# A change to a kernel

A Trainium2 kernel in raw Bass. Each change is traced through the code before it is run; then its result is given, and at the end why.

## The inputs

From the reference program:

~~~python
kernel_name = 'mk_vit_tower_d2_tok_img768_r4_1c9512'
~~~

The reference program's inputs, by name, type and shape:

~~~text
x: float32 [16, 3, 96, 96]
L0_tok_W_proj: float32 [192, 768]
L0_tok_b_proj: float32 [192]
L0_attn_gamma: float32 [192]
L0_attn_beta: float32 [192]
L0_attn_w_qkv: float32 [192, 2304]
L0_attn_w_out: float32 [768, 192]
L0_attn_b_out: float32 [192]
L0_ffn_w_in: float32 [1024, 192]
L0_ffn_g_in: float32 [192]
L0_ffn_w_out: float32 [192, 512]
L0_ffn_g_out: float32 [512]
L1_attn_qkv_weight: float32 [576, 192]
L1_attn_q_bias: float32 [192]
L1_attn_v_bias: float32 [192]
L1_attn_proj_weight: float32 [192, 192]
L1_attn_proj_bias: float32 [192]
L1_attn_ttt_lr_weight: float32 [12, 1, 192]
L1_attn_ttt_lr_bias: float32 [12, 1]
L1_attn_ttt_norm_weight: float32 [12, 16]
L1_attn_ttt_norm_bias: float32 [12, 16]
L1_attn_W1: float32 [12, 16, 16]
L1_attn_b1: float32 [12, 1, 16]
L1_ffn_gate_w: float32 [8, 192]
L1_ffn_w13: float32 [8, 1024, 192]
L1_ffn_w2: float32 [8, 192, 512]
L1_ffn_norm_w: float32 [8, 192]
~~~

## The kernel

This version passes the check below. Parts that the changes do not touch are left out, as marked.

~~~python
import math
from contextlib import ExitStack
import numpy as np
import concourse.bass as bass
from concourse import mybir
F32, BF16, F16, U32 = mybir.dt.float32, mybir.dt.bfloat16, mybir.dt.float16, mybir.dt.uint32
ALU, ACT, AX = mybir.AluOpType, mybir.ActivationFunctionType, mybir.AxisListType
B, NP, D = 16, 36, 192
T = B * NP
CPP = 768
KC = CPP // 128
NT = -(-T // 128)
HF = D // 2
AH, AD = 12, 64
HP = AH // 2
PAIRS = B // 2
FH = 512
TH, TD = 12, 16
G3 = 3
TT = -(-B // G3)
TR = G3 * NP
E, CAP = 8, int(math.ceil(1.25 * 2 * T / 8))
SH = CAP // 2
PARTS = ((0, 0), (0, 1), (1, 0))
MAGIC = 12582912.0
ROWS = {}
# ... lines 27 to 31 left out
NROW = _at
def rows_of(i):
    return min(128, T - 128 * i)
def tower(nc, d, out):
    ctx = ExitStack()
    with ctx:
        def sb(name, shape, dt=F32):
            return ctx.enter_context(nc.sbuf_tensor(name, shape, dt))
        def sem(name):
            return ctx.enter_context(nc.semaphore(name))
        bank = [ctx.enter_context(nc.psum_tensor(f"bank{i}", [128, 512], F32)) for i in range(8)]
        v_scr = nc.dram_tensor("v_scratch", (T, AH * 2 * AD), F16).ap()
        V_W, K_W, WQKV_W = B * HP * 128, HP * B * 72, 2 * 3 * AH * AD
# ... lines 45 to 54 left out
        w13p, w2p = [], []
# ... lines 56 to 84 left out
        P = carve(at, 3, 432)
        P16 = carve(at, 2, 2, 432, dt=F16)
        PT = carve(at, 2, 2, 768, rows=72, dt=F16)
# ... lines 88 to 96 left out
        CZ = carve(at, TT, 2 * D + TH, rows=TR)
        XH = carve(at, TT, D, rows=TR)
        GG = carve(at, TT, D, rows=TR)
        o_sq = at[0]
        SQ = carve(at, TT, D, rows=TR)
# ... lines 102 to 105 left out
        KM_N, PAD = 2 * G3 * 2 * (HF + 1), 32
        KM_W = (KM_N + PAD) // 2
# ... lines 108 to 114 left out
        W_N = 2 * 2 * G3 * HF
# ... lines 116 to 119 left out
        def weight_parts(n, rows=HF):
            nonlocal o_w7
            v = arenaK[0:rows, o_w7:o_w7 + 2 * n].bitcast(F16).rearrange("p (x j n) -> p x j n", x=2, j=2)
            o_w7 += 2 * n
            return v
# ... lines 125 to 153 left out
        def row(name, r=128):
            o, n = ROWS[name]
            return rows[0:r, o:o + n]
# ... lines 157 to 167 left out
        stage_a, stage2 = sb("stage_a", [128, 4 * FH]), sb("stage2", [128, 4, D])
        stage13 = stage_a[0:HF, :].rearrange("p (j n) -> p j n", j=2)
# ... lines 170 to 194 left out
        kw = sb("kw", [128, NT])
        free = [sem(f"bank{i}_evacuated") for i in range(8)]
        full = [sem(f"bank{i}_filled") for i in range(8)]
        dve_s, act_s, pool_s = sem("dve_step"), sem("act_step"), sem("pool_step")
        ln_arg, ln_pow, ln_x = sem("ln_arg"), sem("ln_pow"), sem("ln_x")
        ld = {}
        def loaded(name):
            if name not in ld:
                ld[name] = sem(f"loaded_{name}")
            return ld[name]
        zeroed, idb_made = sem("zeroed"), sem("identity_bf16")
        v_stored, vbd_loaded = sem("v_stored"), [sem(f"v_of_pair{p}_loaded") for p in range(PAIRS)]
        exped, rinved, normed, hbias = sem("exped"), sem("rinved"), sem("normed"), sem("hbias")
        x_round, q_ready, yg_done, sq_done, arg2, pow2, y_round, yi_done = (sem(n) for n in (
            "xi_rounded", "xi_quantised", "y_times_g", "ysq_done", "y_arg", "y_pow", "y_rounded", "yi_quantised"))
        wq_part, wq_sum, wq_done = sem("weight_sums"), sem("weights_rounded"), sem("weights_quantised")
        bdw1_done = sem("bdw1_done")
        split_hi, split_lo = sem("expert_hi"), sem("expert_lo")
        x_hi, x_lo, wv_hi, wv_lo, wqk_hi, wqk_lo, wo_hi, wo_lo = (sem(n) for n in (
            "patch_hi", "patch_lo", "wv_hi", "wv_lo", "wqk_hi", "wqk_lo", "wo_hi", "wo_lo"))
        xn_hi, xn_lo, q_hi, k_hi, v_hi, p_hi, p_lo, ao_hi = (sem(n) for n in (
            "xn_hi", "xn_lo", "q_hi", "k_hi", "v_hi", "p_hi", "p_lo", "ao_hi"))
        tt_sq, tt_var, tt_sqrt, tt_sig, tt_g, tt_ghi, tt_glo = (sem(n) for n in (
            "ttt_square", "ttt_var", "ttt_sqrt", "ttt_sigmoid", "ttt_grad", "ttt_grad_hi", "ttt_grad_lo"))
        tw_hi, tw_lo, x1_hi, k1_hi, km_hi, km_lo, q1_hi = (sem(n) for n in (
            "ttt_weight_hi", "ttt_weight_lo", "ttt_x_hi", "ttt_k_hi", "ttt_k_masked_hi", "ttt_k_masked_lo", "ttt_q_hi"))
        w_hi, w_lo, z_copied, sq_lo, e_done, o_done, o_hi, o_lo = (sem(n) for n in (
            "ttt_w_hi", "ttt_w_lo", "ttt_z_copied", "ttt_zsq_lo", "ttt_rstd_spread",
            "ttt_out", "ttt_out_hi", "ttt_out_lo"))
        mk_done, pos_done, lam, ex1, cw_done, xs_f, xs_hi, xs_done = (sem(n) for n in (
            "mask_done", "pos_done", "logit_gap", "gap_exp", "cw_done", "xs_scaled", "xs_hi", "xs_lo"))
        oh_done, oht_done, z_done, acth, act_done, yp_done, moe_combined = (sem(n) for n in (
            "onehot", "onehotT", "z_split", "act_hi", "act_lo", "y_split", "moe_combined"))
        fin, stored = sem("output_ready"), sem("output_stored")
        use, count = {}, [0] * 8
        ring = [0, list(range(8))]
        def plan(*key, at=None):
            if at is None:
                at = ring[1][ring[0] % len(ring[1])]
                ring[0] += 1
            use[key] = (at, count[at])
            count[at] += 1
# ... lines 237 to 243 left out
        for hp in range(HP):
# ... lines 245 to 248 left out
            for n in range(2):
                plan("q", hp, n)
        for s in range(PAIRS + 3):
            if s < PAIRS:
                plan("S", s)
# ... lines 254 to 262 left out
        FFN_ORDER = [("xiT", 0), ("xiT", 1), ("xiT", 2), ("gate", 0), ("gate", 1), ("xiT", 3), ("xiT", 4)] + [
# ... lines 264 to 311 left out
        def at_bank(*key):
            return bank[use[key][0]]
        def claim(eng, *key):
            b, n = use[key]
            if n:
                eng.wait_ge(free[b], n)
            return bank[b]
        def wait_full(eng, *key):
            b, n = use[key]
            eng.wait_ge(full[b], n + 1)
            return bank[b]
        def wait_evac(eng, *key):
            b, n = use[key]
            eng.wait_ge(free[b], n + 1)
        def fills(ins, *key):
            ins.then_inc(full[use[key][0]], 1)
        def frees(ins, *key):
            ins.then_inc(free[use[key][0]], 1)
        class Steps:
            def __init__(self, eng, s):
                self.eng, self.s, self.n = eng, s, 0
            def do(self, ins):
                ins.then_inc(self.s, 1)
                self.n += 1
            def settle(self):
                if self.n:
                    self.eng.wait_ge(self.s, self.n)
            def then(self, ins):
                self.do(ins)
                self.settle()
        def split_high(act, e):
            if e == 0:
                wait_full(act, "PV", PAIRS - 1)
            act.wait_ge(loaded("e13"), 16 * (e + 1))
            act.wait_ge(loaded("e2"), 16 * (e + 1))
            nc.scalar.activation(w13p[e][:, 0], stage13, ACT.Copy).then_inc(split_hi, 1)
            nc.scalar.activation(w2p[e][:, 0], stage2[:], ACT.Copy).then_inc(split_hi, 1)
        def split_low(pool, e):
            pool.wait_ge(split_hi, 2 * e + 2)
            nc.gpsimd.tensor_tensor(w13p[e][:, 1], stage13, w13p[e][:, 0], ALU.subtract).then_inc(split_lo, 1)
            nc.gpsimd.tensor_tensor(w2p[e][:, 1], stage2[:], w2p[e][:, 0], ALU.subtract).then_inc(split_lo, 1)
        block = ctx.enter_context(nc.Block())
        @block.sync
        def _(sp):
            def load(dst, name, src=None):
                sp.dma_start(dst, d[name] if src is None else src).then_inc(loaded(name), 16)
            for k in range(KC):
                sp.dma_start(xraw[:, k, :], d["xT"][:, k, :]).then_inc(loaded(f"x{k}"), 16)
                sp.dma_start(wpraw[:, k, :], d["wpT"][:, k, :]).then_inc(loaded(f"x{k}"), 16)
            load(rows[:], "rows", d["rows"].partition_broadcast(128))
            load(idf[:], "idf")
            load(cols[:], "cols")
            load(idh[:], "idh")
            for name, o in (("wv", 2 * AH * AD), ("wk", AH * AD), ("wq", 0)):
                load(wqkvraw[:, :, o:o + AH * AD], name, d["wqkv"][:, :, o:o + AH * AD])
            load(stage13, "w_in")
            load(stage2[:], "w_out2")
            for name, t in [("tri", tri), ("iota", iota), ("iota8", iota8), ("slot", slot),
                            ("bmask", bmask), ("hsel", hsel), ("bd", bd), ("nw", nw), ("wvT", wb[:, :, D:2 * D]),
                            ("wkn", wkn), ("w1s", w1s), ("wpj", wpj), ("gateT", gateT)]:
                load(t if name == "wvT" else t[:], name)
            load(wa[:], "wa")
            load(wb[:, :, 2 * D:], "lrT")
            for i in range(NT):
                r = rows_of(i)
                wait_evac(sp, "v", i, 0)
                wait_evac(sp, "v", i, 1)
                sp.dma_start(v_scr[128 * i:128 * i + r, :], v_sb[0:r, i].rearrange("p h c x -> p (h c x)")).then_inc(v_stored, 16)
            sp.wait_ge(v_stored, 16 * NT)
            sp.wait_ge(zeroed, 2)
            src = v_scr.rearrange("(b k) (h y n) -> y k b h n", k=NP, h=HP, y=2)
            for b in range(B):
                for y_ in range(2):
                    sp.dma_start(Vbd[NP * y_:NP * y_ + NP, b, :, y_].rearrange("p h c x -> p h (c x)"),
                                 src[y_, :, b]).then_inc(vbd_loaded[b // 2], 16)
            sp.wait_ge(wq_done, 2)
            load(woraw, "woT")
            for e in range(E):
                if e == 0:
                    sp.wait_ge(wo_lo, 1)
                if e:
                    sp.wait_ge(split_lo, 2 * e)
                    sp.wait_ge(split_hi, 2 * e)
                sp.dma_start(stage13, d["w13"][:, e]).then_inc(loaded("e13"), 16)
                sp.dma_start(stage2[:], d["w2"][:, e]).then_inc(loaded("e2"), 16)
            for i in range(NT):
                r = rows_of(i)
                sp.wait_ge(fin, i + 1)
                sp.dma_start(out[128 * i:128 * i + r, :], h[0:r, i, :]).then_inc(stored, 16)
            sp.wait_ge(stored, 16 * NT)
        @block.tensor
        def _(pe):
            mm, tr = nc.tensor.matmul, nc.tensor.transpose
            for i in range(NT):
# ... lines 406 to 416 left out
            def x_transposed(key, ln, tiles=range(NT)):
                pe.wait_ge(loaded("idf"), 16)
                for i in tiles:
                    r = rows_of(i)
                    bk = claim(pe, key, i)
                    pe.wait_ge(ln_x, NT * ln + i + 1)
                    for j in range(2):
                        ins = tr(bk[0:HF, 128 * j:128 * j + r], xc[0:r, i, HF * j:HF * j + HF], idf[0:r, 0:r])
                    fills(ins, key, i)
# ... lines 426 to 458 left out
            def output_projection(i):
                pe.wait_ge(wo_lo, 1)
                r = rows_of(i)
                wait_evac(pe, "PV", min(PAIRS - 1, (128 * (i + 1) - 1) // 72))
                bk = claim(pe, "wo", i)
                for hp in range(HP):
                    for n, (a_, w_) in enumerate(PARTS):
                        ins = mm(bk[0:r, 0:D], aoT[:, a_, hp, 128 * i:128 * i + r], woT[:, w_, hp, :],
                                 start=hp + n == 0, stop=hp == HP - 1 and n == 2)
                fills(ins, "wo", i)
# ... lines 469 to 503 left out
            def xi_transposed(i):
                r = rows_of(i)
                bk = claim(pe, "xiT", i)
                pe.wait_ge(q_ready, i + 1)
                bv = bk[0:HF, :].bitcast(BF16)
                for j in range(2):
                    ins = tr(bv[:, 128 * j:128 * j + r], xi[0:r, i, HF * j:HF * j + HF], idb[0:r, 0:r])
                fills(ins, "xiT", i)
            def gate_up(i):
                r = rows_of(i)
                pe.wait_ge(wq_done, 2)
                wait_evac(pe, "xiT", i)
                for key, o in (("gate", FH), ("up", 0)):
                    bk = claim(pe, key, i)
                    for j in range(2):
                        ins = mm(bk[0:r, :], xiT[:, j, 128 * i:128 * i + r], wiq[:, j, o:o + FH], start=j == 0, stop=j == 1)
                    fills(ins, key, i)
# ... lines 521 to 629 left out
            def logits(i):
                r = rows_of(i)
                wait_evac(pe, "x2T", i)
                bk = at_bank("logits")
                for j in range(2):
                    ins = mm(bk[0:r, E * i:E * i + E], xnT[:, j, 128 * i:128 * i + r], gateT[:, j, :], start=j == 0, stop=j == 1)
                if i == NT - 1:
                    fills(ins, "logits")
# ... lines 638 to 676 left out
                                     oh[0:r, e % 2, i, :], start=i == 0 and x == 0, stop=i == NT - 1 and x == 1)
                for s in range(2):
                    for i in range(NT):
                        r = rows_of(i)
                        ins = mm(bk[0:SH, 2 * CAP + 2 * s:2 * CAP + 2 * s + 2], oh[0:r, e % 2, i, SH * s:SH * s + SH],
                                 cwp[0:r, i, e, :], start=i == 0, stop=i == NT - 1)
                fills(ins, "z", e)
            def up_gate(e):
                pe.wait_ge(z_done, e + 1)
                pe.wait_ge(split_hi, 2 * e + 2)
                pe.wait_ge(split_lo, 2 * e + 2)
                for rnd in range(2):
                    for key, o in (("g", 0), ("u", FH)):
                        bk = claim(pe, key, e, rnd)
                        for m in range(2):
                            f = o + 128 * (2 * rnd + m)
                            n = 0
                            for wx, zx in ((0, 0), (0, 1), (1, 0)):
                                for j in range(2):
                                    ins = mm(bk[:, CAP * m:CAP * m + CAP], w13p[e][:, wx, j, f:f + 128], zp[:, zx, j, :],
                                             start=n == 0, stop=n == 5)
                                    n += 1
                        fills(ins, key, e, rnd)
            def down(e):
                pe.wait_ge(act_done, e + 1)
                bk = claim(pe, "y", e)
                for s in range(2):
                    n = 0
                    for m in range(4):
                        for wx, ax in ((0, 0), (0, 1), (1, 0)):
                            ins = mm(bk[0:SH, D * s:D * s + D], actp[:, ax, m, SH * s:SH * s + SH], w2p[e][:, wx, m, :],
                                     start=n == 0, stop=n == 11)
                            n += 1
                fills(ins, "y", e)
# ... lines 711 to 734 left out
        def _(dve):
            st_ = Steps(dve, dve_s)
            v = nc.vector
            def stats(i, A, c, second=None):
                r = rows_of(i)
                st_.then(v.bn_stats(st[0:r, i, :], h[0:r, i, :]))
                st_.then(v.bn_aggr(mv[0:r, i, :], st[0:r, i, :]))
                if second:
                    st_.do(v.tensor_scalar(arg[0:r, NT + i:NT + i + 1], mv[0:r, i, 1:2], *second, ALU.mult, ALU.add))
                v.tensor_scalar(arg[0:r, i:i + 1], mv[0:r, i, 1:2], A, c, ALU.mult, ALU.add).then_inc(ln_arg, 1)
            def normalise(n, i, last=True):
                r = rows_of(i)
                dve.wait_ge(ln_pow, n)
                ins = v.tensor_scalar(xc[0:r, i, :], h[0:r, i, :], mv[0:r, i, 0:1], rs[0:r, i:i + 1], ALU.subtract, ALU.mult)
                if last:
                    ins.then_inc(ln_x, 1)
                return ins
# ... lines 752 to 773 left out
            dve.wait_ge(loaded("w_out2"), 16)
            v.tensor_reduce(wsum[0:HF, 0:1], stage13[:, :, :], AX.XY, ALU.add, apply_absolute_value=True).then_inc(wq_part, 1)
            v.tensor_reduce(wsum[:, 1:2], stage2[:, :, :], AX.XY, ALU.add, apply_absolute_value=True).then_inc(wq_part, 1)
            for i in range(NT):
                r = rows_of(i)
# ... lines 779 to 792 left out
            for hp in range(HP):
                if hp == 2:
                    st_.then(v.tensor_scalar(stage2[:], stage2[:], sw[:, 1:2], 1.0, ALU.mult, ALU.min))
                    v.tensor_scalar(stage2[:], stage2[:], -1.0, MAGIC, ALU.max, ALU.add).then_inc(wq_sum, 1)
                if hp == 3:
                    st_.then(v.tensor_scalar(stage13[:], stage13[:], sw[0:HF, 0:1], 1.0, ALU.mult, ALU.min))
                if hp == 4:
                    v.tensor_scalar(stage13[:], stage13[:], -1.0, MAGIC, ALU.max, ALU.add).then_inc(wq_sum, 1)
                for n in range(2):
                    bk = wait_full(dve, "k", hp, n)
# ... lines 803 to 845 left out
            def residual(i):
                r = rows_of(i)
                bk = wait_full(dve, "wo", i)
                frees(v.tensor_tensor(h[0:r, i, :], bk[0:r, 0:D], h[0:r, i, :], ALU.add), "wo", i)
                wait_evac(dve, "wo", i)
                stats(i, 1.0 + 1e-6, 1e-11)
            dve.wait_ge(hbias, 1)
            for s in range(PAIRS + 3):
# ... lines 854 to 875 left out
                if 0 <= p < PAIRS:
                    bk = wait_full(dve, "PT", p, 1)
                    if p >= 2:
                        wait_full(dve, "PV", p - 2)
                    frees(v.tensor_copy(PT[:, p % 2, 1, :], bk[0:72, :].bitcast(F16)[:, 0:768]), "PT", p, 1)
                p = s - 3
                if 0 <= p < PAIRS:
                    bk = wait_full(dve, "PV", p)
                    dve.wait_ge(ao_hi, p + 1)
                    o = slice(72 * p, 72 * p + 72)
# ... lines 886 to 966 left out
            def heads(ap, n):
                return ap[:, n * NH3:(n + 1) * NH3]
            def flat(x, n):
                return x[:, 3 * n:3 * n + 3, :].rearrange("p t (h c) -> p (t h) c", c=TD)
            def bc(ap):
                return ap.unsqueeze(2).broadcast_to([TR, NH3, TD])
# ... lines 973 to 989 left out
            def linear(n):
                for t in range(3 * n, 3 * n + 3):
                    bk = wait_full(dve, "B", t)
                    frees(v.tensor_tensor(CZ[:, t, :], bk[0:TR, 0:2 * D + TH], rowb[:, :], ALU.add), "B", t)
                for t in range(3 * n, 3 * n + 3):
                    bk = wait_full(dve, "A", t)
                    dve.wait_ge(k1_hi, t + 1)
                    if t >= 3:
                        dve.wait_ge(km_lo, t - 2)
                    frees(v.tensor_tensor(K16[:, t % 3, 1, :], bk[0:TR, 0:D], K16[:, t % 3, 0, :], ALU.subtract), "A", t)
            def w_step(t):
                for j in range(2):
                    bk = wait_full(dve, "gW", t, j)
                    if t >= 2 and j == 0:
                        dve.wait_ge(w_lo, t - 1)
                    frees(v.tensor_tensor(Wt[:, t % 2, j, :].rearrange("p (g n) -> p g n", g=G3),
                                          bk[0:HF + 1, 0:G3 * HF].rearrange("p (g n) -> p g n", g=G3),
                                          bd[:, :].unsqueeze(1).broadcast_to([HF + 1, G3, HF]), ALU.mult), "gW", t, j)
            def q_low():
                for jo in range(2):
                    for m in range(2):
                        bk = wait_full(dve, "Q", jo, m)
                        dve.wait_ge(q1_hi, 2 * jo + m + 1)
                        o = slice(288 * m, 288 * m + 288)
                        frees(v.scalar_tensor_tensor(out=q16[0:HF, 1, jo, o], in0=bk[0:HF, 0:288], scalar=cols[:, 8 + jo:9 + jo],
                                                     in1=q16[0:HF, 0, jo, o], op0=ALU.add, op1=ALU.subtract), "Q", jo, m)
            def rstd_spread(n):
                wait_evac(dve, "var", 3 * n + 2)
                r_ = rstd(n, 2 + n + 1)
                e_ = E16[:, 3 * n:3 * n + 3]
                rb = r_.rearrange("p (t h) -> p t h", h=TH).unsqueeze(3).broadcast_to([TR, 3, TH, TD])
                st_.then(v.tensor_copy(e_[:, :, 0, :].rearrange("p t (h c) -> p t h c", c=TD), rb))
                v.tensor_tensor(e_[:, :, 1, :].rearrange("p t (h c) -> p t h c", c=TD), rb,
                                e_[:, :, 0, :].rearrange("p t (h c) -> p t h c", c=TD), ALU.subtract).then_inc(e_done, 1)
# ... lines 1024 to 1097 left out
            for i in range(NT):
                r = rows_of(i)
                bk = wait_full(dve, "proj", i)
                frees(v.tensor_tensor(h[0:r, i, :], bk[0:r, 0:D], h[0:r, i, :], ALU.add), "proj", i)
                wait_evac(dve, "proj", i)
                stats(i, 1.0, 1e-5, (1.0 + 0.25e-6, 0.25e-11))
                if i >= 1:
# ... lines 1105 to 1163 left out
            def onehots(e):
                if e >= 2:
                    wait_full(dve, "z", e - 2)
                for i in range(NT):
                    r = rows_of(i)
                    ins = v.tensor_scalar(oh[0:r, e % 2, i, :], iota[0:r, :], posf[0:r, i, e:e + 1], None, ALU.is_equal)
                    if i < NT - 1:
                        st_.do(ins)
                ins.then_inc(oh_done, 1)
            def onehots_t(e):
                wait_evac(dve, "posb", e, 0)
                wait_evac(dve, "posb", e, 1)
                if e >= 2:
                    dve.wait_ge(moe_combined, e - 1)
                st_.do(v.tensor_scalar(ohT[:, e % 2, 0, :], posb[:, :], slot[:, 0:1], None, ALU.is_equal))
                v.tensor_scalar(ohT[:, e % 2, 1, :], posb[:, :], slot[:, 1:2], None, ALU.is_equal).then_inc(oht_done, 1)
            def z_split(e):
                wait_evac(dve, "z", e)
                if e >= 1:
                    wait_full(dve, "u", e - 1, 1)
                st_.then(v.tensor_copy(zp[:, 0], zf[:, :, :]))
                v.tensor_tensor(zp[:, 1], zf[:, :, :], zp[:, 0], ALU.subtract).then_inc(z_done, 1)
                st_.then(v.tensor_tensor(cws[:, e % 2, :], cwx[:, e % 2, :, 0], cwx[:, e % 2, :, 1], ALU.add))
# ... lines 1187 to 1229 left out
        def _(act):
            st_ = Steps(act, act_s)
            a = nc.scalar.activation
            def table(function):
                act.wait_ge(pool_s, 1)
                st_.then(a(warm[:, :], half_[:, 0:1], function, scale=-1.0))
# ... lines 1236 to 1262 left out
            for hp in range(HP):
                if hp == 4:
                    act.wait_ge(wq_sum, 1)
                    a(w2q[:], stage2[:], ACT.Identity, bias=nmagic[:, 0:1]).then_inc(wq_done, 1)
                for n in range(2):
                    bk = wait_full(act, "k", hp, n)
# ... lines 1269 to 1273 left out
                for n in range(2):
                    bk = wait_full(act, "q", hp, n)
                    a(qT[:, 0, hp, 288 * n:288 * n + 288], bk[:, 0:288], ACT.Copy, scale=AD ** -0.5).then_inc(q_hi, 1)
            act.wait_ge(wq_sum, 2)
            a(wiq[:], stage13[:], ACT.Identity, bias=nmagic[0:HF, 0:1]).then_inc(wq_done, 1)
            for s in range(PAIRS + 3):
                if s < PAIRS:
                    wait_evac(act, "S", s)
                    a(P[:, s % 3, :], P[:, s % 3, :], ACT.Exp).then_inc(exped, 1)
                p = s - 2
                if 0 <= p < PAIRS:
                    if p >= 2:
                        wait_full(act, "PV", p - 2)
                    bk = wait_full(act, "PT", p, 0)
                    frees(a(PT[:, p % 2, 0, :], bk[0:72, :].bitcast(F16)[:, 0:768], ACT.Copy), "PT", p, 0)
                p = s - 1
                if 0 <= p < PAIRS:
                    act.wait_ge(normed, p + 1)
                    if p >= 2:
                        wait_full(act, "PT", p - 2, 0)
                    a(P16[:, p % 2, 0, :], P[:, p % 3, :], ACT.Copy).then_inc(p_hi, 1)
                p = s - 3
                if 0 <= p < PAIRS:
                    bk = wait_full(act, "PV", p)
                    a(aoT[:, 0, :, 72 * p:72 * p + 72], bk[:, 0:432].rearrange("p (h q) -> p h q", h=HP),
                      ACT.Copy).then_inc(ao_hi, 1)
                if s == 4:
                    act.wait_ge(loaded("woT"), 16)
                    a(woT[:, 0], woraw, ACT.Copy).then_inc(wo_hi, 1)
            split_high(act, 0)
            table(ACT.Silu)
            for name in ("wa", "wpj"):
                act.wait_ge(loaded(name), 16)
            a(wa16[:, 0], wa[:, :, :], ACT.Copy).then_inc(tw_hi, 1)
            a(wpj16[:, 0], wpj[:, :, :], ACT.Copy).then_inc(tw_hi, 1)
            def xi_quantised(tiles):
                for i in tiles:
                    r = rows_of(i)
                    act.wait_ge(x_round, i + 1)
                    a(xi[0:r, i, :], xc[0:r, i, :], ACT.Identity, bias=nmagic[0:r, 0:1]).then_inc(q_ready, 1)
                for i in tiles:
                    r = rows_of(i)
                    bk = wait_full(act, "xiT", i)
                    frees(a(xiT[:, :, 128 * i:128 * i + r],
                            bk[0:HF, :].bitcast(BF16)[:, 0:256].rearrange("p (j n) -> p j n", j=2)[:, :, 0:r], ACT.Copy), "xiT", i)
            xi_quantised(range(3))
            for s in range(NT + 3):
                if s < NT:
                    i, r = s, rows_of(s)
                    bk = wait_full(act, "gate", i)
                    frees(a(sg[0:r, i % 4, :], bk[0:r, :], ACT.Silu, scale=c1[0:r, i:i + 1]), "gate", i)
                if s == 0:
                    xi_quantised(range(3, NT))
# ... lines 1327 to 1357 left out
            def k_high(t):
                bk = wait_full(act, "A", t)
                if t >= 3:
                    act.wait_ge(km_hi, t - 2)
                a(K16[:, t % 3, 0, :], bk[0:TR, 0:D], ACT.Copy).then_inc(k1_hi, 1)
            def z_square(n):
                wait_evac(act, "B", 3 * n + 2)
                a(SQ[:, 3 * n:3 * n + 3, :], CZ[:, 3 * n:3 * n + 3, D:2 * D], ACT.Square).then_inc(tt_sq, 1)
            def rates(n):
                a(sig[:, 3 * n:3 * n + 3, :], CZ[:, 3 * n:3 * n + 3, 2 * D:], ACT.Sigmoid).then_inc(tt_sig, 1)
            def roots(k):
                n = k % 2
                if k < 2:
                    act.wait_ge(tt_var, k + 1)
                else:
                    for t in range(3 * n, 3 * n + 3):
                        wait_evac(act, "var", t)
                a(hv[1][:, n * 36:n * 36 + 36], hv[0][:, n * 36:n * 36 + 36], ACT.Sqrt).then_inc(tt_sqrt, 1)
            def gradient_high(n):
                act.wait_ge(tt_g, n + 1)
                a(G16[:, 3 * n:3 * n + 3, 0, :], GG[:, 3 * n:3 * n + 3, :], ACT.Copy).then_inc(tt_ghi, 1)
            table(ACT.Sqrt)
            z_square(0)
            for t in range(3):
                k_high(t)
            roots(0)
            rates(0)
            table(ACT.Sqrt)
            split_high(act, 1)
            for t in range(3, 6):
                k_high(t)
            gradient_high(0)
            z_square(1)
            act.wait_ge(zeroed, 5)
            for j in range(2):
                for n in range(2):
                    bk = wait_full(act, "Q", j, n)
                    a(q16[0:HF, 0, j, 288 * n:288 * n + 288], bk[0:HF, 0:288], ACT.Identity, bias=cols[:, 8 + j:9 + j])
# ... lines 1396 to 1400 left out
            def w_high(t):
                wait_evac(act, "gW", t, 0)
                wait_evac(act, "gW", t, 1)
                if t >= 2:
                    wait_full(act, "Z", t - 2)
                a(W16[t % 2][:, 0], Wt[:, t % 2], ACT.Copy).then_inc(w_hi, 1)
            def z_high(u):
                bk = wait_full(act, "Z", u)
                z = bk[0:HF, 0:2 * TR]
                a(zT[:, u], z.rearrange("p (j n) -> p j n", j=2), ACT.Copy).then_inc(z_copied, 1)
                if u >= 2:
                    wait_full(act, "var", u - 2)
                frees(a(sq16[:, u % 2, 0, :], z, ACT.Square), "Z", u)
            w_high(0)
            w_high(1)
            split_high(act, 2)
            gradient_high(1)
            for t in range(2, TT + 2):
                if t < TT:
                    w_high(t)
                z_high(t - 2)
                if t == 6:
                    roots(2)
            roots(3)
            table(ACT.Exp)
            split_high(act, 3)
            for n in range(2):
                act.wait_ge(o_done, n + 1)
                for j in range(2):
                    c = slice(3 * TR * n, 3 * TR * (n + 1))
                    ins = a(xnp[:, 0, j, c].rearrange("p (t n) -> p t n", t=3), zT[:, 3 * n:3 * n + 3, j, :], ACT.Copy)
                    if j == 0:
                        st_.do(ins)
                ins.then_inc(o_hi, 1)
            for i in range(NT):
                r = rows_of(i)
                bk = wait_full(act, "x2T", i)
                if i == 0:
                    wait_full(act, "proj", NT - 1)
                frees(a(xnT[:, :, 128 * i:128 * i + r], bk[0:HF, 0:256].rearrange("p (j n) -> p j n", j=2)[:, :, 0:r],
                        ACT.Copy), "x2T", i)
            for i in range(NT):
                r = rows_of(i)
                act.wait_ge(xs_f, i + 1)
                a(xsp[0:r, 0, i, :], xs[0:r, i, :], ACT.Copy).then_inc(xs_hi, 1)
            act.wait_ge(lam, 1)
            a(wts[:, :, 1], wts[:, :, 0], ACT.Exp).then_inc(ex1, 1)
            table(ACT.Silu)
            split_high(act, 4)
            for s in range(E):
                if s >= 1:
                    act.wait_ge(oht_done, s)
                for c in range(2):
                    bk = wait_full(act, "posb", s, c)
                    n = (384, T - 384)[c]
                    frees(a(posb[:, 384 * c:384 * c + n], bk[0:SH, 0:n], ACT.Copy), "posb", s, c)
                bk = wait_full(act, "z", s)
                if s >= 1:
                    act.wait_ge(z_done, s)
                if s >= 2:
                    act.wait_ge(yp_done, s - 1)
                for j in range(2):
                    st_.do(a(zf[:, j, :], bk[0:HF, CAP * j:CAP * j + CAP], ACT.Copy, scale=nw[:, j, s:s + 1]))
                frees(a(cwx[:, s % 2], bk[0:SH, 2 * CAP:2 * CAP + 4].rearrange("p (s x) -> p s x", s=2), ACT.Copy), "z", s)
                if s in (1, 3, 5):
                    split_high(act, 5 + s // 2)
                for rnd in range(2):
                    bk = wait_full(act, "g", s, rnd)
                    if s >= 1:
                        wait_evac(act, "u", s - 1, rnd)
                    frees(a(sgm[:, rnd, :], bk[:, 0:2 * CAP], ACT.Silu), "g", s, rnd)
                wait_evac(act, "u", s, 0)
                wait_evac(act, "u", s, 1)
                if s >= 1:
                    wait_full(act, "y", s - 1)
                a(actp[:, 0], actf[:, :, :], ACT.Copy).then_inc(acth, 1)
        @block.gpsimd
        def _(pool):
            st_ = Steps(pool, pool_s)
            g = nc.gpsimd
            g.memset(half_[:], -0.5).then_inc(pool_s, 1)
            st_.n += 1
# ... lines 1483 to 1489 left out
            def power(sem_in, n, i, o, sem_out):
                r = rows_of(i)
                pool.wait_ge(sem_in, n)
                g.tensor_tensor(rs[0:r, o + i:o + i + 1], arg[0:r, o + i:o + i + 1], half_[0:r, 0:1], ALU.pow).then_inc(sem_out, 1)
            def weight_low(n, w, w16):
                pool.wait_ge(tw_hi, n + 1)
                g.tensor_tensor(w16[:, 1], w[:, :, :], w16[:, 0], ALU.subtract).then_inc(tw_lo, 1)
            for i in range(NT):
                power(ln_arg, i + 1, i, 0, ln_pow)
            for n in range(2):
                pool.wait_ge(wqk_hi, n + 1)
                o = slice(768 - 768 * n, 1536 - 768 * n)
                g.tensor_tensor(wqkv[:, 1, :, o], wqkvraw[:, :, o], wqkv[:, 0, :, o], ALU.subtract).then_inc(wqk_lo, 1)
            pool.wait_ge(wqk_lo, 2)
            pool.wait_ge(wv_lo, 1)
            wait_full(pool, "embed", NT - 1)
            g.memset(arenaV[0:72, :], 0.0).then_inc(zeroed, 1)
            pool.wait_ge(ln_x, NT)
            pool.wait_ge(loaded("rows"), 16)
            for i in range(NT):
                r = rows_of(i)
                ins = g.tensor_tensor(h[0:r, i, :], h[0:r, i, :], row("b_out", r), ALU.add)
                if i < NT - 1:
                    st_.do(ins)
            ins.then_inc(hbias, 1)
            for p in range(PAIRS):
                pool.wait_ge(rinved, p + 1)
                pv = P[:, p % 3, :].rearrange("p (h k) -> p h k", k=NP)
                g.tensor_tensor(pv, pv, ri[:, p % 2, :].unsqueeze(2).broadcast_to([128, AH, NP]), ALU.mult).then_inc(normed, 1)
                if p == 4:
                    pool.wait_ge(wo_hi, 1)
                    g.tensor_tensor(woT[:, 1], woraw, woT[:, 0], ALU.subtract).then_inc(wo_lo, 1)
            for i in range(NT):
                power(ln_arg, NT + i + 1, i, 0, ln_pow)
            split_low(pool, 0)
            weight_low(0, wa, wa16)
            weight_low(1, wpj, wpj16)
            for s in range(NT + 1):
                if s < NT:
                    i, r = s, rows_of(s)
                    wait_evac(pool, "up", i)
                    g.tensor_tensor(sg[0:r, i % 4, :], y[0:r, i % 3, :], row("g_out", r), ALU.mult).then_inc(yg_done, 1)
                if s >= 1:
                    power(arg2, s, s - 1, NT, pow2)
            weight_low(2, bdw1, base16)
            for i in range(NT):
                power(ln_arg, 2 * NT + i + 1, i, 0, ln_pow)
            g.memset(xnp[:, :, :, T:], 0.0).then_inc(zeroed, 1)
            wait_full(pool, "down", NT - 1)
            st_.do(g.memset(W16f[:, :, W_N:], 0.0))
            st_.do(g.memset(base16f[:, 4 * HF:], 0.0))
            st_.settle()
            for t in range(TT):
                st_.do(g.memset(Kmf[t][:, KM_N:], 0.0))
# ... lines 1544 to 1548 left out
            for t in range(TT):
                wait_evac(pool, "A", t)
                for x, done in enumerate((km_hi, km_lo)):
                    g.tensor_tensor(Km[t][:, x, :, :, 0:HF],
                                    K16[:, t % 3, x, :].rearrange("p (j n) -> p j n", j=2).unsqueeze(1).broadcast_to([TR, G3, 2, HF]),
                                    bmask[:, :].unsqueeze(2).unsqueeze(3).broadcast_to([TR, G3, 2, HF]), ALU.mult).then_inc(done, 1)
                if t == 0:
                    st_.do(g.memset(qtb[:, :, T:], 0.0))
                    st_.do(g.memset(q16[:, 1, :, :], 0.0))
                    st_.then(g.memset(q16[0:HF, 0, :, T:], 0.0))
                    g.memset(q16[HF:HF + 1, 0, :, :], 1.0).then_inc(zeroed, 1)
                    pool.wait_ge(zeroed, 5)
                if t == 2:
                    split_low(pool, 1)
            for t in range(TT):
                if t == 2:
                    split_low(pool, 2)
                pool.wait_ge(w_hi, t + 1)
                g.tensor_tensor(W16[t % 2][:, 1], Wt[:, t % 2], W16[t % 2][:, 0], ALU.subtract).then_inc(w_lo, 1)
            pool.wait_ge(ln_x, 2 * NT)
            for i in range(NT):
                r = rows_of(i)
                ins = g.tensor_tensor(h[0:r, i, :], h[0:r, i, :], row("pb", r), ALU.add)
                if i < NT - 1:
                    st_.do(ins)
            ins.then_inc(hbias, 1)
            split_low(pool, 3)
            for i in range(NT):
                r = rows_of(i)
                pool.wait_ge(ln_arg, 3 * NT + i + 1)
                both = [x[0:r, :].rearrange("p (x n) -> p x n", x=2)[:, :, i] for x in (rs, arg, half_)]
                g.tensor_tensor(both[0], both[1], both[2], ALU.pow).then_inc(ln_pow, 1)
                if i == 1:
                    wait_full(pool, "proj", NT - 1)
                    st_.then(g.memset(lg[:], 0.0))
                    g.memset(posf[:], 0.0).then_inc(zeroed, 1)
            split_low(pool, 4)
            split_low(pool, 5)
            split_low(pool, 6)
            split_low(pool, 7)
def laid_out(x):
    c = np.ascontiguousarray
    def tiles(a, p):
        return c(a.reshape(a.shape[0] // p, p, *a.shape[1:]).swapaxes(0, 1))
    patches = x["x"].reshape(B, 3, 6, 16, 6, 16).transpose(1, 3, 5, 0, 2, 4).reshape(CPP, T)
    rows = [x["L1_attn_v_bias"], x["L0_tok_b_proj"], x["L1_attn_ttt_lr_bias"].reshape(-1), x["L0_attn_b_out"], x["L0_ffn_g_in"],
            x["L0_ffn_g_out"], x["L1_attn_proj_bias"], x["L1_attn_ttt_norm_weight"].reshape(-1),
            x["L1_attn_ttt_norm_bias"].reshape(-1), x["L1_attn_b1"].reshape(-1)]
    qkv = x["L1_attn_qkv_weight"]
    img = np.arange(TR) // NP
    head = np.arange(HF) // TD
    return {
        "xT": tiles(patches, 128),
        "wpT": tiles(x["L0_tok_W_proj"].T, 128),
        "rows": np.concatenate(rows),
        "cols": c(np.concatenate([x[n].reshape(2, HF) for n in (
            "L0_attn_gamma", "L0_attn_beta", "L1_attn_ttt_norm_weight", "L1_attn_ttt_norm_bias", "L1_attn_q_bias")]).T),
        "wqkv": tiles(x["L0_attn_w_qkv"], HF),
        "woT": tiles(x["L0_attn_w_out"], 128),
        "w_in": tiles(x["L0_ffn_w_in"].T, HF),
        "w_out2": tiles(x["L0_ffn_w_out"].T, 128),
        "wa": tiles(qkv[0:2 * D].T, HF),
        "wvT": tiles(qkv[2 * D:].T, HF),
        "wkn": tiles(qkv[D:2 * D], HF),
        "lrT": tiles(x["L1_attn_ttt_lr_weight"].reshape(TH, D).T, HF),
        "w1s": tiles(x["L1_attn_W1"].reshape(D, TD), HF),
        "wpj": tiles(x["L1_attn_proj_weight"].T, HF),
        "gateT": tiles(x["L1_ffn_gate_w"].T, HF),
        "nw": tiles(x["L1_ffn_norm_w"].T, HF),
        "w13": c(x["L1_ffn_w13"].transpose(2, 0, 1).reshape(2, HF, E, 2 * FH).transpose(1, 2, 0, 3)),
        "w2": c(x["L1_ffn_w2"].transpose(2, 0, 1).reshape(4, 128, E, D).transpose(1, 2, 0, 3)),
        "idf": np.eye(128, dtype=np.float32),
        "idh": np.eye(128, dtype=np.float16),
        "tri": np.triu(np.ones((128, 128)), 1).astype(np.float16),
        "iota": c(np.broadcast_to(np.arange(CAP), (128, CAP)).astype(np.float16)),
        "iota8": c(np.broadcast_to(np.arange(E), (128, E)).astype(np.float32)),
        "slot": np.arange(CAP).reshape(2, SH).T.astype(np.float32).copy(),
        "bmask": (img[:, None] == np.arange(G3)).astype(np.float32),
        "hsel": c((np.arange(D)[:, None] // TD == np.arange(TH)).astype(np.float16).reshape(2, HF, TH).swapaxes(0, 1)),
        "bd": np.concatenate([head[:, None] == head[None, :], np.ones((1, HF), bool)]).astype(np.float32),
    }
def kernel(**inputs):
    import concourse.bacc as _bacc
    from concourse.bass_utils import run_bass_kernel_spmd as _run
    nc = _bacc.Bacc("TRN2", target_bir_lowering=False, num_devices=1)
    arrays = laid_out({k: np.asarray(v) for k, v in inputs.items()})
    d = {}
    for name, a in arrays.items():
        d[name] = nc.dram_tensor(f"in_{name}", a.shape, mybir.dt.from_np(a.dtype), kind="ExternalInput").ap()
    out = nc.dram_tensor("out_0", (T, D), F32, kind="ExternalOutput").ap()
    tower(nc, d, out)
    r = _run(nc, [{f"in_{k}": a for k, a in arrays.items()}], core_ids=[0])
    return r.results[0]["out_0"].reshape(B, NP, D)
~~~

## The check

Each version is built for the chip and then run in the instruction-level simulator with its race detector on. The run must end, and the outputs must be finite and agree with the reference within bounds. A version can fail by a data race, a semaphore race, a deadlock, NaN or inf, wrong values, a read of memory that it has not written, or a refusal by the build. The simulator fills memory that was never written with NaN and refuses most reads of bytes that still belong to an earlier tile. The race detector takes semaphore waits and drains, with what follows from them, as order. Queue order serves between TensorE's matmuls and transposes, except in the row-tile case below; on another engine it does not order a compute instruction's write after an earlier compute instruction's read, whatever the distance. It also counts as data races, when nothing orders them, two engines on one PSUM bank and 32-partition quadrant, reads included; two matmuls from different row tiles of one tiling mode into one bank and quadrant; and two Pool instructions in which different Q7 cores both read or both write the same 16 partitions, the cores being counted from each operand's start partition. A wait on an engine's compute instruction covers its earlier compute instructions. Most reads of SBUF or PSUM bytes last written under another tensor's name are refused, padding included.

## Change 1, to the kernel above

~~~diff
--- before.py
+++ after.py
@@ -209,7 +209,9 @@
             "xi_rounded", "xi_quantised", "y_times_g", "ysq_done", "y_arg", "y_pow", "y_rounded", "yi_quantised"))
         wq_part, wq_sum, wq_done = sem("weight_sums"), sem("weights_rounded"), sem("weights_quantised")
         bdw1_done = sem("bdw1_done")
-        split_hi, split_lo = sem("expert_hi"), sem("expert_lo")
+        ehi_loaded = [sem(f"expert{e}_hi_loaded") for e in range(E)]
+        elo_loaded = [sem(f"expert{e}_lo_loaded") for e in range(E)]
+        negated = sem("expert_hi_negated")
         x_hi, x_lo, wv_hi, wv_lo, wqk_hi, wqk_lo, wo_hi, wo_lo = (sem(n) for n in (
             "patch_hi", "patch_lo", "wv_hi", "wv_lo", "wqk_hi", "wqk_lo", "wo_hi", "wo_lo"))
         xn_hi, xn_lo, q_hi, k_hi, v_hi, p_hi, p_lo, ao_hi = (sem(n) for n in (
@@ -339,17 +341,21 @@
             def then(self, ins):
                 self.do(ins)
                 self.settle()
-        def split_high(act, e):
+        def expert_high(pool, e):
             if e == 0:
-                wait_full(act, "PV", PAIRS - 1)
-            act.wait_ge(loaded("e13"), 16 * (e + 1))
-            act.wait_ge(loaded("e2"), 16 * (e + 1))
-            nc.scalar.activation(w13p[e][:, 0], stage13, ACT.Copy).then_inc(split_hi, 1)
-            nc.scalar.activation(w2p[e][:, 0], stage2[:], ACT.Copy).then_inc(split_hi, 1)
-        def split_low(pool, e):
-            pool.wait_ge(split_hi, 2 * e + 2)
-            nc.gpsimd.tensor_tensor(w13p[e][:, 1], stage13, w13p[e][:, 0], ALU.subtract).then_inc(split_lo, 1)
-            nc.gpsimd.tensor_tensor(w2p[e][:, 1], stage2[:], w2p[e][:, 0], ALU.subtract).then_inc(split_lo, 1)
+                wait_full(pool, "PV", PAIRS - 1)
+            if e == E - 1:
+                wait_full(pool, "proj", NT - 1)
+            nc.gpsimd.dma_start(w13p[e][:, 0], d["w13"][:, e]).then_inc(ehi_loaded[e], 16)
+            nc.gpsimd.dma_start(w2p[e][:, 0], d["w2"][:, e]).then_inc(ehi_loaded[e], 16)
+        def negate_high(act, e):
+            act.wait_ge(ehi_loaded[e], 32)
+            nc.scalar.activation(w13p[e][:, 1], w13p[e][:, 0], ACT.Copy, scale=-1.0).then_inc(negated, 1)
+            nc.scalar.activation(w2p[e][:, 1], w2p[e][:, 0], ACT.Copy, scale=-1.0).then_inc(negated, 1)
+        def expert_low(pool, e):
+            pool.wait_ge(negated, 2 * e + 2)
+            nc.gpsimd.dma_start(w13p[e][:, 1], d["w13"][:, e], accum_op=ALU.add).then_inc(elo_loaded[e], 16)
+            nc.gpsimd.dma_start(w2p[e][:, 1], d["w2"][:, e], accum_op=ALU.add).then_inc(elo_loaded[e], 16)
         block = ctx.enter_context(nc.Block())
         @block.sync
         def _(sp):
@@ -386,14 +392,6 @@
                                  src[y_, :, b]).then_inc(vbd_loaded[b // 2], 16)
             sp.wait_ge(wq_done, 2)
             load(woraw, "woT")
-            for e in range(E):
-                if e == 0:
-                    sp.wait_ge(wo_lo, 1)
-                if e:
-                    sp.wait_ge(split_lo, 2 * e)
-                    sp.wait_ge(split_hi, 2 * e)
-                sp.dma_start(stage13, d["w13"][:, e]).then_inc(loaded("e13"), 16)
-                sp.dma_start(stage2[:], d["w2"][:, e]).then_inc(loaded("e2"), 16)
             for i in range(NT):
                 r = rows_of(i)
                 sp.wait_ge(fin, i + 1)
@@ -683,8 +681,8 @@
                 fills(ins, "z", e)
             def up_gate(e):
                 pe.wait_ge(z_done, e + 1)
-                pe.wait_ge(split_hi, 2 * e + 2)
-                pe.wait_ge(split_lo, 2 * e + 2)
+                pe.wait_ge(ehi_loaded[e], 32)
+                pe.wait_ge(elo_loaded[e], 32)
                 for rnd in range(2):
                     for key, o in (("g", 0), ("u", FH)):
                         bk = claim(pe, key, e, rnd)
@@ -1300,7 +1298,7 @@
                 if s == 4:
                     act.wait_ge(loaded("woT"), 16)
                     a(woT[:, 0], woraw, ACT.Copy).then_inc(wo_hi, 1)
-            split_high(act, 0)
+            negate_high(act, 0)
             table(ACT.Silu)
             for name in ("wa", "wpj"):
                 act.wait_ge(loaded(name), 16)
@@ -1383,7 +1381,7 @@
             roots(0)
             rates(0)
             table(ACT.Sqrt)
-            split_high(act, 1)
+            negate_high(act, 1)
             for t in range(3, 6):
                 k_high(t)
             gradient_high(0)
@@ -1413,7 +1411,7 @@
                 frees(a(sq16[:, u % 2, 0, :], z, ACT.Square), "Z", u)
             w_high(0)
             w_high(1)
-            split_high(act, 2)
+            negate_high(act, 2)
             gradient_high(1)
             for t in range(2, TT + 2):
                 if t < TT:
@@ -1423,7 +1421,7 @@
                     roots(2)
             roots(3)
             table(ACT.Exp)
-            split_high(act, 3)
+            negate_high(act, 3)
             for n in range(2):
                 act.wait_ge(o_done, n + 1)
                 for j in range(2):
@@ -1446,7 +1444,7 @@
             act.wait_ge(lam, 1)
             a(wts[:, :, 1], wts[:, :, 0], ACT.Exp).then_inc(ex1, 1)
             table(ACT.Silu)
-            split_high(act, 4)
+            negate_high(act, 4)
             for s in range(E):
                 if s >= 1:
                     act.wait_ge(oht_done, s)
@@ -1463,7 +1461,7 @@
                     st_.do(a(zf[:, j, :], bk[0:HF, CAP * j:CAP * j + CAP], ACT.Copy, scale=nw[:, j, s:s + 1]))
                 frees(a(cwx[:, s % 2], bk[0:SH, 2 * CAP:2 * CAP + 4].rearrange("p (s x) -> p s x", s=2), ACT.Copy), "z", s)
                 if s in (1, 3, 5):
-                    split_high(act, 5 + s // 2)
+                    negate_high(act, 5 + s // 2)
                 for rnd in range(2):
                     bk = wait_full(act, "g", s, rnd)
                     if s >= 1:
@@ -1519,9 +1517,10 @@
                 if p == 4:
                     pool.wait_ge(wo_hi, 1)
                     g.tensor_tensor(woT[:, 1], woraw, woT[:, 0], ALU.subtract).then_inc(wo_lo, 1)
+            for e in range(E - 1):
+                expert_high(pool, e)
             for i in range(NT):
                 power(ln_arg, NT + i + 1, i, 0, ln_pow)
-            split_low(pool, 0)
             weight_low(0, wa, wa16)
             weight_low(1, wpj, wpj16)
             for s in range(NT + 1):
@@ -1531,6 +1530,7 @@
                     g.tensor_tensor(sg[0:r, i % 4, :], y[0:r, i % 3, :], row("g_out", r), ALU.mult).then_inc(yg_done, 1)
                 if s >= 1:
                     power(arg2, s, s - 1, NT, pow2)
+            expert_low(pool, 0)
             weight_low(2, bdw1, base16)
             for i in range(NT):
                 power(ln_arg, 2 * NT + i + 1, i, 0, ln_pow)
@@ -1559,10 +1559,10 @@
                     g.memset(q16[HF:HF + 1, 0, :, :], 1.0).then_inc(zeroed, 1)
                     pool.wait_ge(zeroed, 5)
                 if t == 2:
-                    split_low(pool, 1)
+                    expert_low(pool, 1)
             for t in range(TT):
                 if t == 2:
-                    split_low(pool, 2)
+                    expert_low(pool, 2)
                 pool.wait_ge(w_hi, t + 1)
                 g.tensor_tensor(W16[t % 2][:, 1], Wt[:, t % 2], W16[t % 2][:, 0], ALU.subtract).then_inc(w_lo, 1)
             pool.wait_ge(ln_x, 2 * NT)
@@ -1572,7 +1572,7 @@
                 if i < NT - 1:
                     st_.do(ins)
             ins.then_inc(hbias, 1)
-            split_low(pool, 3)
+            expert_low(pool, 3)
             for i in range(NT):
                 r = rows_of(i)
                 pool.wait_ge(ln_arg, 3 * NT + i + 1)
@@ -1582,10 +1582,11 @@
                     wait_full(pool, "proj", NT - 1)
                     st_.then(g.memset(lg[:], 0.0))
                     g.memset(posf[:], 0.0).then_inc(zeroed, 1)
-            split_low(pool, 4)
-            split_low(pool, 5)
-            split_low(pool, 6)
-            split_low(pool, 7)
+            expert_high(pool, E - 1)
+            expert_low(pool, 4)
+            expert_low(pool, 5)
+            expert_low(pool, 6)
+            expert_low(pool, 7)
 def laid_out(x):
     c = np.ascontiguousarray
     def tiles(a, p):
~~~

### Trace

1. The hunks in order.
 - Semaphores: `split_hi` and `split_lo` go. `ehi_loaded[0..7]`, `elo_loaded[0..7]` and `negated` arrive.
 - Helpers: `split_high`/`split_low` become `expert_high` (Pool DMA, fp32 DRAM to fp16 part 0), `negate_high` (ScalarE, part 0 to part 1, scale -1) and `expert_low` (Pool DMA, accumulate-add of fp32 into part 1).
 - SP: the eight loads into `stage13`/`stage2` go, with waits on `wo_lo`, `split_lo` and `split_hi`.
 - PE `up_gate`: waits on `ehi_loaded[e]` and `elo_loaded[e]` at 32.
 - ScalarE: `negate_high` stands where `split_high` stood.
 - Pool: `expert_high` 0 to 6 after the softmax loop; `expert_low(0)` after the FFN loop; `expert_low` 1 to 7 at the old `split_low` places; `expert_high(7)` just before `expert_low(4)`.

2. Shapes. `stage13` is [96, 2, 1024], and `w13p[e][:, 0]` took it whole in the old activation. `d["w13"][:, e]` comes from an array laid out (HF, E, 2, 1024), hence [96, 2, 1024]. `d["w2"][:, e]` is [128, 4, 192], as was `stage2`. All four DMA operands match, and their last dims are contiguous runs of 4096 and 768 source bytes.

3. Is each DMA legal on its issuer? High casts fp32 to fp16. Low casts and accumulates. The Trainium skill (DMA: Bandwidth & Descriptors) puts both casting and per-element accumulation on the GpSimd queue only; all four are `nc.gpsimd.dma_start`. Destinations are SBUF. It does not say that the two features exclude each other. Whether the builder has a low-precision objection to an fp16 accumulate is not visible, so this remains a residual risk.

4. Arithmetic. Part 0 = fp16(w). ScalarE writes exactly -fp16(w) to part 1, since negation is exact and Copy computes in fp32. The DMA forms -hi + w. If the add is in fp32 and rounded once, part 1 = fp16(w - hi), the old value. If the source were rounded first, part 1 would be 0 and the product would keep only hi, a relative error near 2^-11 per weight. That would be a loss of precision rather than a wrong formula. Each destination element is named once, so the accumulate does not collide with itself.

5. Semaphore values. `ehi_loaded[e]` receives 16 from w13 and 16 from w2. Every wait is for 32, the full total, so partial completions of two DMAs cannot satisfy it. `elo_loaded[e]` is the same. `negated` increments twice per expert in ScalarE order: e=0 gives 2, e=4 gives 10, e=7 gives 16; `expert_low(e)` waits 2e+2. Each of these has one producer engine.

6. Low against negate: could the read-modify-write start before -hi lands? `pool.wait_ge(negated, 2 * e + 2)` precedes both low DMAs and covers both activations. PE waits for `elo_loaded[e]`, so it reads neither -hi nor a partial sum. PE reads part 0 while nothing writes it.

7. Does part 0 exist before ScalarE reads it? `act.wait_ge(ehi_loaded[e], 32)` comes first. For e=7, at s=5, the DMA is issued after the Pool loop that waits on `ln_arg` up to 4*NT. Those come from DVE's residual after proj, before the MoE loop.

8. Deadlock, first case. Pool issues high 0 after `wait_full(pool, "PV", 7)`. PE's last PV needs `normed` 8, issued by Pool earlier in the p loop. It does not need the later `power` calls. ScalarE then passes `negate_high(0)` and goes on to FFN. `expert_low(0)` needs `negated` 2, long since given. Closed.

9. Middle and last cases. `expert_low(1)` in the `Km` loop at t=2 needs `negated` 4. ScalarE reaches it after `k_high(0..2)`, `roots(0)`, `rates(0)`, exactly where `split_high(1)` stood, and Pool had already waited on that. `expert_low(5)` needs 12, from ScalarE at s=1; 6 at s=3; 7 at s=5. Before s=5's negate, ScalarE needs PE work up to z(5) and `yp_done` 4, so experts up to 4, whose low parts Pool has issued by then. `expert_high(7)` precedes `expert_low(4)` and waits only on `proj`, already waited for at i=1. No cycle.

10. Removed SP waits. `sp.wait_ge(wo_lo, 1)` guarded the reload of `stage13`. No later write to the stage buffers remains in the printed lines; PE has its own `pe.wait_ge(wo_lo, 1)`. SP's stores wait on `fin`. The last reads under the names `stage13` and `stage2` are the quantisations, unchanged.

11. Does Pool's read of `woraw` at p=4 conflict with a high DMA? Even if the bytes met, `normed` at p=5 follows that read on Pool and feeds PV 5 on PE. The wait on PV 7 thus covers it through the chain `normed`, `p_hi`, PT, PV. Ordered.

12. The riskiest point: highs 1 to 6 now land right after attention instead of during the second layer. Which bytes are those? The placement of `w13p`/`w2p` is in left-out lines. An expert takes 2048 + 768 = 2816 words, eight take 22528; `V_W` + `K_W` + `WQKV_W` = 12288 + 6912 + 4608 = 23808. This fits experts taking over the V, K and projection-weight regions, all read by PE before PV 7 fills. The full wait on PV 7 covers PE's earlier reads, and through PE's own waits the `vbd_loaded` DMAs and the K writers.

13. What lives later in those arenas? `weight_parts` carves `arenaK` from `o_w7`, by its name the last expert's place, for weights such as `wa16`, `wpj16` and `base16`. Only 1280 words are spare, so a tenant larger than that could hardly avoid an expert. `expert_high` holds e=7 back with `if e == E - 1: wait_full(pool, "proj", NT - 1)`, after PE has read `wpj16` last. Whether an FFN or TTT buffer shares experts 1 to 6 cannot be read off; no printed line shows one.

14. ScalarE's write of part 1 needs the old readers finished too. It follows `ehi_loaded[e]`, hence Pool's PV or proj wait. The same chain serves `wa16`, written after `negate_high(0)`.

15. Semaphore count: about 139 named before, two named and two `loaded` ones removed, 17 added, so about 152 against 256 per core.

16. Weighing. Every printed wait closes its hazard, with no cycle and no shape fault. The riskiest new access is the early high DMA for experts 1 to 6, closed by `wait_full(pool, "PV", PAIRS - 1)` as far as printed lines go. Next come a hidden tenant of those bytes (race) and a refusal of the fp16 accumulate. The forecast is a pass.

Verdict before the run: it passes the check (chance of passing: 67 in 100).

### Result

The version passed the check.

## Why change 1 passed

A near version deadlocked:

~~~text
DeadlockException: Deadlock detected!
simulate(): machine quiescent with 15 timeline(s) still parked — deadlock:
  Core 0: ACT waits for PL, PL waits for ACT.
  Core 0: ACT is stuck at I-4838 (Activation, kernel.py:353): expert0_hi_loaded (Sem149) is 0 and must be >= 32. PL I-5320 (DMACopy, kernel.py:349) would add 16, but comes 2 instructions after I-5316, where PL is stuck; 1 more instruction would add to it.
  Core 0: PL is stuck at I-5316 (TensorTensor, kernel.py:1494): ttt_weight_hi (Sem189) is 0 and must be >= 1. ACT I
~~~

From that version to this one:

~~~diff
--- before.py
+++ after.py
@@ -1518,10 +1518,10 @@
                     pool.wait_ge(wo_hi, 1)
                     g.tensor_tensor(woT[:, 1], woraw, woT[:, 0], ALU.subtract).then_inc(wo_lo, 1)
+            for e in range(E - 1):
+                expert_high(pool, e)
             for i in range(NT):
                 power(ln_arg, NT + i + 1, i, 0, ln_pow)
             weight_low(0, wa, wa16)
             weight_low(1, wpj, wpj16)
-            for e in range(E - 1):
-                expert_high(pool, e)
             for s in range(NT + 1):
                 if s < NT:
~~~

The easiest break was a cycle between Pool and ScalarE. ScalarE runs `negate_high(act, 0)`, which waits for `ehi_loaded[0]` at 32, and only then issues the copies that increment `tw_hi`. Pool's `weight_low(0, wa, wa16)` waits for `tw_hi` at 1. The loop `for e in range(E - 1): expert_high(pool, e)` must therefore come before `weight_low` on Pool, and here it does. Its only wait for e=0 to 6 is `wait_full(pool, "PV", PAIRS - 1)`. That fill needs Pool's softmax loop, already issued, and ScalarE's attention loop, which precedes `negate_high(act, 0)`.

The near version has the same loop after the first two `weight_low` calls. Its message names both sides: ACT at I-4838 with `expert0_hi_loaded` 0 of 32, and PL at I-5316 with `ttt_weight_hi` 0 of 1, with the DMA I-5320 behind it. The moved loop is the whole printed difference.

The rule comes from the code and the message: each engine issues in order, so a DMA behind a blocked wait never starts. The full 32 from two DMAs of 16 agrees with the Trainium skill's DMA page. The cast and accumulate are issued from GpSimd, where that page puts them. The simulator pass says nothing further about the chip.

The trace in hindsight. Step 8 decided it: Pool issues the high loads right after the softmax loop. It never names `weight_low` or `tw_hi`, the pair on which the near version stuck, so step 16's "no cycle" rested on an incomplete list.

Step 1 is false in "the eight loads into": the removed loop runs eight times with two DMAs each, sixteen loads.

Step 15's 139 and 152 recount correctly. The message's Sem149 and Sem189 fit numbering that likely starts at 100, so 152 would end at 251, much tighter than the step suggests.

Steps 12 and 13 rest on left-out placement lines and a guess about tenants. The pass settles, for the simulator, the doubts on hidden tenants, a refusal of the fp16 accumulate, and accuracy within the check's bounds.

To carry over. When a load moves to the queue of an engine that also computes, list every wait ahead of it on that queue and check that none needs an increment the load's consumer issues only after waiting for the load.
